# A change to a kernel

A Trainium2 kernel in raw Bass. Each change is traced through the code before it is run; then its result is given, and at the end why.

## The inputs

From the reference program:

~~~python
kernel_name = 'mk_cond_seq_d4_seqx_r8_79cba3'
~~~

The reference program's inputs, by name, type and shape:

~~~text
x: float32 [32, 128, 144]
cond_1152: float32 [32, 144]
L0_cond_P: float32 [144, 64]
L0_cond_W: float32 [2016, 144]
L0_cond_b: float32 [2016]
L1_cond_qkv_w: float32 [144, 432]
L1_cond_qkv_b: float32 [432]
L1_cond_proj_w: float32 [144, 144]
L1_cond_proj_b: float32 [144]
L1_cond_fc1_w: float32 [144, 576]
L1_cond_fc1_b: float32 [576]
L1_cond_fc2_w: float32 [576, 144]
L1_cond_fc2_b: float32 [144]
L1_cond_ada_w: float32 [144, 864]
L1_cond_ada_b: float32 [864]
L2_cond_g1: float32 [1]
L2_cond_g2: float32 [1]
L2_cond_qkv_w: float32 [432, 144]
L2_cond_qkv_b: float32 [432]
L2_cond_qg: float32 [1]
L2_cond_kg: float32 [1]
L2_cond_proj_w: float32 [144, 144]
L2_cond_proj_b: float32 [144]
L2_cond_fc1_w: float32 [576, 144]
L2_cond_fc1_b: float32 [576]
L2_cond_fc2_w: float32 [144, 576]
L2_cond_fc2_b: float32 [144]
L2_cond_ada_w: float32 [864, 144]
L2_cond_ada_b: float32 [864]
L3_cond_w_adaln: float32 [144, 864]
L3_cond_b_adaln: float32 [864]
L3_cond_w_qkv: float32 [144, 432]
L3_cond_b_qkv: float32 [432]
L3_cond_w_proj: float32 [144, 144]
L3_cond_b_proj: float32 [144]
L3_cond_w_gate: float32 [144, 4]
L3_cond_w1: float32 [4, 144, 576]
L3_cond_b1: float32 [4, 576]
L3_cond_w2: float32 [4, 576, 144]
L3_cond_b2: float32 [4, 144]
~~~

## The kernel

This version passes the check below. Parts that the changes do not touch are left out, as marked.

~~~python
from contextlib import ExitStack
import numpy as np
import concourse.bass as bass
from concourse import mybir
F32 = mybir.dt.float32
BF16 = mybir.dt.bfloat16
F32R = mybir.dt.float32r
ACT = mybir.ActivationFunctionType
ALU = mybir.AluOpType
AX = mybir.AxisListType
P = 128
B = 32
T = 128
D = 144
DT = D - P
H = 16
DH = D // H
HID = 4 * D
MT = 5
HL = HID - 4 * P
R = 64
E = 4
L = 3
G = 4
PAIRS = B // 2
# ... lines 26 to 28 left out
SM = DH ** -0.5
# ... lines 30 to 32 left out
SPLIT_QKV_W = [0, 3 * D, 3 * D]
MAIN_W = [QKV_W[l] + D + GATE_W[l] + EXPERTS[l] * 4 * D for l in range(L)]
TAIL_W = [QKV_W[l] + D + GATE_W[l] for l in range(L)]
# ... lines 36 to 42 stand in the diff
            return ctx.enter_context(nc.sbuf_tensor(name, shape, dt))
        def sem(name):
            return ctx.enter_context(nc.semaphore(name))
        bank = [ctx.enter_context(nc.psum_tensor(f"bank{i}", [P, 512], F32)) for i in range(8)]
        x_all = sb("x_all", [P, B, D])
        ident = sb("ident", [P, P])
        identb = sb("identb", [P, P], BF16)
        w_main = [sb(f"w_main{l}", [P, MAIN_W[l]]) for l in range(L)]
        w_tail = [sb(f"w_tail{l}", [DT + 1, TAIL_W[l]]) for l in range(L)]
        w_last = [sb(f"w_last{l}", [HL + 1, LAST_W[l]]) for l in range(L)]
        w_hi = [sb(f"w_hi{l}", [P, SPLIT_W[l]], F32R) for l in range(L)]
        w_lo = [sb(f"w_lo{l}", [P, SPLIT_W[l]], F32R) for l in range(L)]
        w_st = [sb(f"w_st{l}", [P, SPLIT_W[l]], F32R) for l in range(L)]
        mod = sb("mod", [P, L, 4, B])
        modt = sb("modt", [P, L, 4, B])
        mean_all = sb("mean_all", [P, B])
        rstd_all = sb("rstd_all", [P, B])
# ... lines 60 to 66 left out
        consts_in = sem("consts_in")
        w_in = [sem(f"w_in{l}") for l in range(L)]
        ones_ready = sem("ones_ready")
        gates_in = sem("gates_in")
# ... lines 71 to 78 left out
        with adapter:
            def asb(name, shape, dt=F32):
                return adapter.enter_context(nc.sbuf_tensor(name, shape, dt))
            qt = asb("qt", [P, D])
            u0 = asb("u0", [P, R])
            u1 = asb("u1", [DT, R])
            ex = asb("ex", [P, PAIRS, R])
            ey = asb("ey", [P, PAIRS, R])
            with ExitStack() as c:
# ... lines 88 to 122 left out
                with nc.Block() as block:
                    @block.sync
                    def _(sp):
# ... lines 126 to 147 left out
                    def _(act):
                        act.dma_start(sk0[:, :], t["skew"][0:P]).then_inc(skew_in, 16)
                        act.dma_start(sk1[:, :], t["skew"][P:]).then_inc(skew_in, 16)
                        act.wait_ge(cond_in, 16)
                        nc.scalar.activation(th[:, :], cond[:, :], ACT.Tanh, scale=0.5).then_inc(th_done, 1)
                        for l in range(L):
                            act.dma_start(w_main[l][:, :], t[f"main{l}"]).then_inc(w_in[l], 16)
                            act.dma_start(w_tail[l][:, :], t[f"tail{l}"]).then_inc(w_in[l], 16)
                            act.dma_start(w_last[l][:, :], t[f"last{l}"]).then_inc(w_in[l], 16)
                        for g in range(L * 2):
                            act.wait_ge(gate_mm, g + 1)
                            f = ACT.Tanh if g // 2 == 1 else ACT.Copy
                            nc.scalar.activation(gates[:, g, :], bank[2 + g // 3][0:B, (g % 3) * D:(g % 3 + 1) * D], f).then_inc(gate_ev, 1)
                        for n in range(0, 8, 2):
                            act.wait_ge(raw_mm, n + 1)
                            nc.scalar.copy(araw[:, n * 512:(n + 1) * 512], bank[4 + n % 4][0:B, :]).then_inc(raw_ev_act, 1)
                    @block.vector
                    def _(dve):
# ... lines 166 to 186 left out
                        nc.vector.scalar_tensor_tensor(out=ex[:, :, :], in0=ex[:, :, :], scalar=2.0 ** -DOUBLINGS,
                                                       in1=sign[:, :].unsqueeze(1).to_broadcast([P, PAIRS, R]), op0=ALU.mult, op1=ALU.mult).then_inc(mod_ev, 1)
                        dve.wait_ge(mod_ev, 9)
                    @block.tensor
                    def _(pe):
                        pe.wait_ge(sil_done, 1)
                        nc.tensor.transpose(bank[0][:, 0:B], sil[:, 0:P], ident[0:B, 0:B])
                        nc.tensor.transpose(bank[0][0:DT, B:2 * B], sil[:, P:D], ident[0:B, 0:B]).then_inc(sct_done, 1)
                        pe.wait_ge(sc_done, 2)
                        pe.wait_ge(ada_in, 64)
                        for l in range(L):
                            for w, col in enumerate((0, 1, 3, 4)):
# ... lines 199 to 202 left out
                                last = nc.tensor.matmul(bank[1][:, o:o + B], adat1[:, l, w, :], sc1[:, :], start=False, stop=True)
                        last.then_inc(ada_done, 1)
                        for g in range(L * 2):
# ... lines 206 to 210 left out
                            last = nc.tensor.matmul(bank[2 + g // 3][0:B, o:o + D], sc1[:, :], ada1[:, g // 2, col * D:(col + 1) * D], start=False, stop=True)
                            if g % 3 == 2:
                                last.then_inc(gate_mm, 3)
                        pe.wait_ge(skew_in, 32)
                        for n in range(8):
                            if n >= 4:
                                pe.wait_ge(raw_ev_dve if n % 2 else raw_ev_act, (n - 4) // 2 + 1)
# ... lines 218 to 223 stand in the diff
                def tsem(name):
                    return c.enter_context(nc.semaphore(name))
                vs = tsb("vs", [R, R, D])
# ... lines 227 to 241 left out
                with nc.Block() as block:
                    @block.sync
                    def _(sp):
                        for l in range(L):
                            sp.dma_start(w_raw[l][:, 0, :], t[f"split{l}"]).then_inc(w_in[l], 16)
                            sp.dma_start(w_raw[l][:, 1, :], t[f"stack{l}"]).then_inc(w_in[l], 16)
                    @block.gpsimd
                    def _(pool):
                        for k in range(R):
                            pool.wait_ge(nrm2_done, k + 1)
                            pool.wait_ge(ones_ready, 1)
                            nc.gpsimd.tensor_tensor(nrm, nrm2, phalf[0:R, :], ALU.pow).then_inc(nrm_done, 1)
                    @block.tensor
                    def _(pe):
                        for k in range(R):
                            pe.wait_ge(reduced, k + 1)
                            nc.tensor.matmul(bank[k % 2][0:R, 0:D], ident[0:R, k:k + 1].to_broadcast([R, R]), qa[:, :], start=True, stop=True).then_inc(row_done, 1)
                        pe.wait_ge(back, 2 * R + 3)
                        nc.tensor.transpose(bank[0][:, 0:R], qt[0:R, 0:P], ident[0:R, 0:R])
                        nc.tensor.transpose(bank[0][0:DT, R:2 * R], qt[0:R, P:D], ident[0:R, 0:R]).then_inc(ut_mm, 1)
                    @block.vector
                    def _(dve):
# ... lines 264 to 293 left out
                        nc.vector.memset(qt[:, :], 0.0).then_inc(back, 1)
                        dve.wait_ge(back, R + 1)
                        nc.vector.tensor_copy(qt[0:R, 0:R], ident[0:R, 0:R]).then_inc(back, 1)
                        for i in range(R):
                            k = R - 1 - i
                            dve.wait_ge(back, R + 2 + i)
                            nc.vector.tensor_tensor(junk[:, :], vs[:, k, :], qt[0:R, :], ALU.mult).then_inc(chain, 1)
# ... lines 301 to 305 left out
                            nc.vector.scalar_tensor_tensor(out=qt[0:R, :], in0=vs[:, k, :], scalar=coef, in1=qt[0:R, :], op0=ALU.mult, op1=ALU.add).then_inc(back, 1)
                        dve.wait_ge(back, 2 * R + 2)
                        nc.vector.tensor_copy(qt[R:P, :], qt[0:R, :]).then_inc(back, 1)
                        dve.wait_ge(ut_mm, 1)
# ... lines 310 to 315 stand in the diff
                def tsem(name):
                    return c.enter_context(nc.semaphore(name))
                a2, a4, a6, poly = (tsb(n, [P, PAIRS, R]) for n in ("a2", "a4", "a6", "poly"))
# ... lines 319 to 321 left out
                HALF = PAIRS // 2
# ... lines 323 to 326 left out
                with nc.Block() as block:
                    @block.scalar
                    def _(act):
                        for l in range(L):
                            act.wait_ge(w_in[l], W_LOADED)
                            nc.scalar.copy(w_hi[l][:, :], w_raw[l][:, 0, :]).then_inc(hi_done, 1)
                            nc.scalar.copy(w_st[l][:, :], w_raw[l][:, 1, :]).then_inc(hi_done, 1)
                    @block.gpsimd
                    def _(pool):
                        for l in range(L):
                            pool.wait_ge(hi_done, 2 * l + 2)
                            if l:
                                pool.wait_ge(lo_done, 3 * l)
                            nc.gpsimd.tensor_tensor(w_lo[l][:, :], w_raw[l][:, 0, :], w_hi[l][:, :], ALU.subtract).then_inc(lo_done, 1)
                            for i, r in enumerate((slice(32, 64), slice(96, 128))):
                                pool.wait_ge(lo_done, 3 * l + 1 + i)
                                nc.gpsimd.tensor_tensor(w_st[l][r, :], w_raw[l][r, 1, :], w_st[l][r, :], ALU.subtract).then_inc(lo_done, 1)
                        pool.wait_ge(lo_done, 3 * L)
                    @block.tensor
                    def _(pe):
                        def product(lhs, rhs, h, dst):
                            for q in range(HALF):
                                for half in range(2):
                                    rows = slice(half * R, (half + 1) * R)
                                    last = nc.tensor.matmul(bank[dst][rows, q * R:(q + 1) * R], lhs[rows, h * HALF + q, :], rhs[rows, h * HALF + q, :],
# ... lines 352 to 367 left out
                    def _(dve):
# ... lines 369 to 388 left out
                        for h in range(2):
                            dve.wait_ge(prod_done, 7 + h)
                            dve.wait_ge(term, 5)
                            nc.vector.tensor_tensor(halves(a4, h), halves(ex, h), bank[2 + h][:, :], ALU.subtract).then_inc(evac_done, 1)
                        dve.wait_ge(evac_done, 9)
                        nc.vector.tensor_tensor(ex[:, :, :], a2[:, :, :], a4[:, :, :], ALU.add).then_inc(evac_done, 1)
                        nc.vector.tensor_tensor(ey[:, :, :], a2[:, :, :], a4[:, :, :], ALU.subtract).then_inc(term, 1)
                        dve.wait_ge(term, 6)
                        for s in range(DOUBLINGS):
                            for h in range(2):
                                dve.wait_ge(prod_done, 8 + 4 * s + 2 * h + 2)
                                for m, b in ((ex, 0), (ey, 1)):
                                    if s == 0 and h == 0 and b == 0:
                                        dve.wait_ge(evac_done, 10)
                                    elif s:
                                        dve.wait_ge(evac_done, 10 + 4 * s - 4 + 2 * h + 1 + b)
# ... lines 405 to 410 stand in the diff
                def tsem(name):
                    return c.enter_context(nc.semaphore(name))
# ... lines 413 to 415 left out
                xt1 = tsb("xt1", [DT, 2, 2 * T])
# ... lines 417 to 428 left out
                with nc.Block() as block:
                    @block.gpsimd
                    def _(pool):
                        def stage(q, u):
                            nc.gpsimd.tensor_copy(xc[:, u, :, :], x_all[:, bass.ds(q * 2, 2), :]).then_inc(staged, 1)
                            nc.gpsimd.tensor_copy(yc[:, u, :], ey[:, q, :]).then_inc(staged, 1)
                        stage(0, 0)
                        stage(1, 1)
                        with nc.gpsimd.Fori(1, PAIRS // 2) as i:
                            for u in range(2):
                                pool.wait_ge(ones_ready, 1)
                                pool.wait_ge(x_done, i * 2 - 1 + u)
                                stage(i * 2 + u, u)
                    @block.tensor
                    def _(pe):
                        with nc.tensor.Fori(0, PAIRS // 2) as i:
                            for u in range(2):
# ... lines 446 to 449 left out
                                for s in range(2):
                                    last = nc.tensor.transpose(bank[1][0:DT, s * T:(s + 1) * T], xc[:, u, s, P:D], ident[:, :])
# ... lines 452 to 457 left out
                                for s in range(2):
                                    h = slice(s * R, (s + 1) * R)
                                    nc.tensor.matmul(bank[2][h, 0:T], u0[:, :], xt0[:, u, s * T:(s + 1) * T], start=True, stop=False)
                                    last = nc.tensor.matmul(bank[2][h, 0:T], u1[:, :], xt1[:, u, s * T:(s + 1) * T], start=False, stop=True)
                                last.then_inc(z_mm, 1)
                                pe.wait_ge(z_done, n + 1)
                                for s in range(2):
                                    h = slice(s * R, (s + 1) * R)
                                    last = nc.tensor.matmul(bank[4 + s][:, 0:D], zt[h, u, :], bm[h, u, :], start=True, stop=True)
                                last.then_inc(rot_mm, 1)
                    @block.scalar
                    def _(act):
                        with nc.scalar.Fori(0, PAIRS // 2) as i:
                            for u in range(2):
                                n = i * 2 + u
                                act.wait_ge(z_mm, n + 1)
                                nc.scalar.copy(zt[:, u, :], bank[2][:, 0:T])
                                nc.scalar.copy(bm[:, u, :], bank[3][:, 0:D]).then_inc(z_done, 1)
                    @block.vector
                    def _(dve):
                        with nc.vector.Fori(0, PAIRS // 2) as i:
                            for u in range(2):
# ... lines 480 to 482 left out
                                nc.vector.tensor_copy(xt1[:, u, :], bank[1][0:DT, 0:2 * T]).then_inc(xt_done, 1)
                                dve.wait_ge(rot_mm, n + 1)
                                for s in range(2):
                                    seq = n * 2 + s
                                    last = nc.vector.tensor_tensor(x_all[:, seq, :], xc[:, u, s, :], bank[4 + s][:, 0:D], ALU.add)
                                last.then_inc(x_done, 1)
                                dve.wait_ge(ones_ready, 1)
                                dve.wait_ge(x_done, n + 1)
                                nc.vector.bn_stats(stats[:, 0, :], x_all[:, n * 2, :])
                                nc.vector.bn_stats(stats[:, 1, :], x_all[:, n * 2 + 1, :]).then_inc(st_done, 1)
# ... lines 493 to 497 left out
                                nc.vector.tensor_copy(mean_all[:, bass.ds(n * 2, 2)], aggr[:, :, 0])
                                nc.vector.tensor_scalar(var_all[:, bass.ds(n * 2, 2)], aggr[:, :, 1], 1e-6, None, ALU.add).then_inc(rs_done, 1)
                        dve.wait_ge(rs_done, PAIRS)
        gate_all = sb("gate_all", [P, 2, B, D])
        with nc.Block() as block:
            @block.sync
            def _(sp):
                load_gates(sp, 0)
                load_gates(sp, 1)
            @block.gpsimd
# ... lines 508 to 513 stand in the diff
                dve.wait_ge(ms, count + 1)
                nc.vector.tensor_scalar(var_all[:, bass.ds(b, 1)], both[:, 1:2], 1e-24 / D, None, ALU.max).then_inc(done, 1)
            else:
                nc.vector.tensor_copy(mean_all[:, bass.ds(b, 1)], both[:, 0:1])
                nc.vector.tensor_scalar(var_all[:, bass.ds(b, 1)], both[:, 1:2], 1e-6, None, ALU.add).then_inc(done, 1)
        with ExitStack() as c:
            def tsb(name, shape, dt=F32):
                return c.enter_context(nc.sbuf_tensor(name, shape, dt))
            turned = nc.dram_tensor("turned", [B, H, T, DH], F32, kind="Internal").ap()
            hn = tsb("h_hn", [P, 2, D])
            ht0 = tsb("h_ht0", [P, 2, T])
            ht1 = tsb("h_ht1", [DT + 1, 2, T])
            qkv = tsb("h_qkv", [P, 2, 3 * D])
            qk_prod = tsb("h_qk_prod", [P, H, H, DH])
            score = tsb("h_score", [P, 2, H, H])
            top = tsb("h_top", [P, H])
            prob = tsb("h_prob", [P, 2, H, H])
            rsum = tsb("h_rsum", [P, 2, H])
            pv_prod = tsb("h_pv_prod", [P, 2, H, H, DH])
            out_h = tsb("h_out", [P, 2, D])
            y = tsb("h_y", [P, 2, D])
            at0 = tsb("h_at0", [P, 2, T])
            at1 = tsb("h_at1", [DT + 1, 2, T])
            upd = tsb("h_upd", [P, 2, D])
            names = ("set hn_done ht_mm ht_done qkv_mm qkv_done qk_done score_done max_done sub_done exp_done sum_done rsum_done pv_done "
                     "pvsum_mm out_done turn_out turn_in y_mm y_done proj_mm upd_done x_new stat_done aggr_done var_new rstd_new").split()
            S = {k: sem("h_" + k) for k in names}
            b_tp, b_mm, b_sum, b_ty, b_pj = bank[0:5]
            def drive(eng, step):
                step(-1, 1, middle=False, sums=False, last=False)
                step(0, 0, sums=False, last=False)
                step(1, 1, last=False)
# ... lines 546 to 551 left out
                step(B - 1, 1, front=False)
                step(B, 0, front=False, middle=False)
                step(B + 1, 1, front=False, middle=False, sums=False)
            with nc.Block() as block:
                @block.tensor
# ... lines 557 to 566 stand in the diff
                                pe.wait_ge(S["out_done"], b - 1)
# ... lines 568 to 606 stand in the diff
                    def step(b, u, front=True, middle=True, sums=True, last=True):
                        w = 1 - u
                        if middle:
                            pool.wait_ge(S["exp_done"], b + 1)
                            if sums and last:
                                pool.wait_ge(S["pvsum_mm"], b - 1)
                            nc.gpsimd.tensor_tensor(pv_prod[:, u, :, :, :], prob[:, u, :, :].rearrange("p h k -> p k h").unsqueeze(3).to_broadcast([P, H, H, DH]),
                                                    qkv[:, u, 2 * D:3 * D].rearrange("p (k d) -> p k d", d=DH).unsqueeze(2).to_broadcast([P, H, H, DH]), ALU.mult).then_inc(S["pv_done"], 1)
                        if last:
                            pool.wait_ge(S["var_new"], b - 1)
                            nc.gpsimd.tensor_tensor(rstd_all[:, bass.ds(b - 2, 1)], var_all[:, bass.ds(b - 2, 1)], mhalf[:, :], ALU.pow).then_inc(S["rstd_new"], 1)
                    drive(nc.gpsimd, step)
                    pool.wait_ge(S["rstd_new"], B)
                @block.sync
                def _(sp):
                    def step(b, u, front=True, middle=True, sums=True, last=True):
                        if not sums:
                            return
                        w = 1 - u
                        sp.wait_ge(S["out_done"], b)
                        sp.dma_start(turned[b - 1].rearrange("h t d -> t h d"), out_h[:, w, :].rearrange("p (h d) -> p h d", d=DH)).then_inc(S["turn_out"], 16)
                        sp.wait_ge(S["turn_out"], b * 16)
                        sp.dma_start(y[:, w, :], turned[b - 1].rearrange("h t d -> (h t d)").rearrange("(p q) -> p q", q=D)).then_inc(S["turn_in"], 16)
                    drive(nc.sync, step)
                @block.vector
                def _(dve):
                    def step(b, u, front=True, middle=True, sums=True, last=True):
                        w = 1 - u
                        nb = b + 1
                        if front:
                            nc.vector.tensor_scalar(hn[:, w, :], x_all[:, nb, :], mean_all[:, bass.ds(nb, 1)], rstd_all[:, bass.ds(nb, 1)], ALU.subtract, ALU.mult).then_inc(S["hn_done"], 1)
                        if middle:
                            dve.wait_ge(S["qkv_done"], b + 1)
                            heads = qkv[:, u, :].rearrange("p (s h d) -> p s h d", s=3, d=DH)
                            nc.vector.tensor_tensor(qk_prod[:, :, :, :], heads[:, 0].unsqueeze(2).to_broadcast([P, H, H, DH]),
                                                    heads[:, 1].unsqueeze(1).to_broadcast([P, H, H, DH]), ALU.mult).then_inc(S["qk_done"], 1)
                        if front:
                            dve.wait_ge(S["ht_mm"], b + 2)
                            nc.vector.tensor_scalar(ht0[:, w, :], b_tp[:, 0:T], mod[:, 0, 1, bass.ds(nb, 1)], mod[:, 0, 0, bass.ds(nb, 1)], ALU.mult, ALU.add).then_inc(S["ht_done"], 1)
                            nc.vector.tensor_scalar(ht1[0:DT, w, :], b_tp[0:DT, T:2 * T], modt[0:DT, 0, 1, bass.ds(nb, 1)], modt[0:DT, 0, 0, bass.ds(nb, 1)], ALU.mult, ALU.add).then_inc(S["ht_done"], 1)
                        if middle:
                            dve.wait_ge(S["qk_done"], b + 1)
                            nc.vector.tensor_reduce(score[:, u, :, :], qk_prod[:, :, :, :], AX.X, ALU.add).then_inc(S["score_done"], 1)
                            dve.wait_ge(S["score_done"], b + 1)
# ... lines 651 to 663 stand in the diff
                            nc.vector.tensor_tensor(upd[:, u, :], b_pj[:, 0:D], gate_all[:, 0, pb, :], ALU.mult).then_inc(S["upd_done"], 1)
                            dve.wait_ge(S["upd_done"], b - 1)
                            nc.vector.tensor_tensor(x_all[:, pb, :], x_all[:, pb, :], upd[:, u, :], ALU.add).then_inc(S["x_new"], 1)
                            dve.wait_ge(ones_ready, 1)
                            dve.wait_ge(S["x_new"], b - 1)
                            nc.vector.bn_stats(stats[:, u, :], x_all[:, pb, :]).then_inc(S["stat_done"], 1)
                            dve.wait_ge(ones_ready, 1)
                            dve.wait_ge(S["stat_done"], b - 1)
# ... lines 672 to 677 stand in the diff
                            dve.wait_ge(S["sum_done"], b + 1)
                            nc.vector.reciprocal(rsum[:, u, :], rsum[:, u, :]).then_inc(S["rsum_done"], 1)
                    nc.vector.memset(ht1[:, :, :], 1.0).then_inc(S["set"], 1)
                    nc.vector.memset(at1[:, :, :], 1.0).then_inc(S["set"], 1)
                    dve.wait_ge(S["set"], 2)
# ... lines 683 to 688 stand in the diff
        S = {k: sem("a_" + k) for k in names}
        bank_hs = [bank[0:2], bank[2:4]]
        b_t, b_mm, b_tp, b_ov = bank[4], bank[5], bank[6], bank[7]
# ... lines 692 to 694 left out
        def attention(l):
            with ExitStack() as c:
# ... lines 697 to 717 left out
                rsum = tsb(f"a{l}_rsum", [P, H])
                at = tsb(f"a{l}_at", [P, 2, D])
                at0 = tsb(f"a{l}_at0", [P, T])
                at1 = tsb(f"a{l}_at1", [DT + 1, T])
                upd = tsb(f"a{l}_upd", [P, 2, D])
                with nc.Block() as block:
                    @block.vector
                    def _(dve):
                        nc.vector.memset(hn_st[:, :, :, :], 0.0).then_inc(S["set_done"], 1)
                        nc.vector.memset(at1[:, :], 1.0).then_inc(S["set_done"], 1)
                        nc.vector.memset(va[:, :, :, :], 0.0).then_inc(S["set_done"], 1)
                        nc.vector.memset(stack[:, :, :, :], 0.0).then_inc(S["set_done"], 1)
                        for s in range(2):
                            nc.vector.tensor_scalar(gq[:, s * H:(s + 1) * H], gain[:, 2 + s:3 + s].to_broadcast([P, H]), DH ** 0.5, None, ALU.mult).then_inc(S["set_done"], 1)
                        dve.wait_ge(S["set_done"], 8 * (l - 1) + 6)
                        nc.vector.memset(va[:, :, :, DH:DH + 1], 1.0).then_inc(S["set_done"], 1)
                        nc.vector.memset(stack[:, 2, :, PIECES * DH:PIECES * DH + 2], 1.0).then_inc(S["set_done"], 1)
                        dve.wait_ge(S["set_done"], 8 * l)
# ... lines 736 to 756 left out
                with nc.Block() as block:
                    @block.sync
                    def _(sp):
                        load_gates(sp, 2 * l + 1)
                    @block.tensor
                    def _(pe):
# ... lines 763 to 809 left out
                                nc.tensor.matmul(b_mm[:, 0:3 * D], hi[:, 1, :], w_st[l][:, wq], start=False, stop=True).then_inc(S["qkv_mm"], 1)
# ... lines 811 to 851 left out
                                nc.tensor.matmul(b_mm[:, 0:D], at1[:, :], wp1, start=False, stop=True).then_inc(S["proj_mm"], 1)
                        drive(nc.tensor, step)
                    @block.scalar
                    def _(act):
# ... lines 856 to 912 left out
                    def _(pool):
# ... lines 914 to 939 left out
                    def _(dve):
# ... lines 941 to 954 left out
                                nc.vector.tensor_scalar(ht[:, 0, :], b_t[:, 0:T], mod[:, l, 1, bass.ds(b + 2, 1)], mod[:, l, 0, bass.ds(b + 2, 1)], ALU.mult, ALU.add).then_inc(S["ht_done"], 1)
                                nc.vector.tensor_scalar(ht[:, 1, :], b_t[:, T:2 * T], modt[:, l, 1, bass.ds(b + 2, 1)], modt[:, l, 0, bass.ds(b + 2, 1)], ALU.mult, ALU.add).then_inc(S["ht_done"], 1)
# ... lines 957 to 1002 left out
                                nc.vector.tensor_tensor(upd[:, u, :], b_mm[:, 0:D], gate_all[:, 0, b - 2, :], ALU.mult).then_inc(S["upd_done"], 1)
# ... lines 1004 to 1018 left out
        def mlp(l):
            experts = E if l == 2 else 1
# ... lines 1021 to 1027 left out
            with ExitStack() as c:
# ... lines 1029 to 1051 left out
                def drive(eng, step):
# ... lines 1053 to 1060 left out
                    step(groups - 1, 1, second=False, front=False)
                    step(groups, 0, second=False, front=False, products=False)
                def width(m):
                    return P if m < MT - 1 else HL
                with nc.Block() as block:
                    @block.tensor
                    def _(pe):
                        def step(g, u, second=True, front=True, products=True, stats_of_last=True):
                            n = g + base
                            w = 1 - u
                            def fc1(e):
                                for m in range(MT):
# ... lines 1073 to 1079 stand in the diff
                                    nc.tensor.matmul(dst, w_hi[l][:, c], hi[:, u, 0, :], start=True, stop=False)
                                    nc.tensor.matmul(dst, w_lo[l][:, c], hi[:, u, 0, :], start=False, stop=False)
# ... lines 1082 to 1090 stand in the diff
                                        wt = w_main[l][:, off2 + (e * 4 + m) * D:off2 + (e * 4 + m + 1) * D] if m < MT - 1 else w_last[l][:, e * D:(e + 1) * D]
                                        mm = nc.tensor.matmul(b_fc2[s // 2][:, (s % 2) * D:(s % 2 + 1) * D], hid[0:k, e % 2 if experts > 1 else u, m, s * T:(s + 1) * T], wt,
                                                              start=(m == 0), stop=(m == MT - 1))
                                    if s % 2:
                                        mm.then_inc(S["fc2_mm"], 1)
                            def transposes():
                                pe.wait_ge(S["hn_done"], n * 2 * G + 6 * G)
                                if front:
                                    pe.wait_ge(S["h_done"], n * 2 * G + 4 * G)
                                for s in range(G):
                                    nc.tensor.transpose(b_h0[:, s * T:(s + 1) * T], hn[:, s, 0:P], ident[:, :])
                                for s in range(G):
                                    if s == 0 and l == 2 and front:
                                        pe.wait_ge(S["lg_done"], n + 2)
                                    mm = nc.tensor.transpose(b_h1[:, s * T:(s + 1) * T], hn_st[:, s, :, :].rearrange("p c f -> p (c f)"), ident[:, :])
                                mm.then_inc(S["h_mm"], 1)
                            def logits():
                                pe.wait_ge(S["set"], 2)
                                pe.wait_ge(S["h_done"], n * 2 * G + 4 * G)
                                for s in range(G):
                                    nc.tensor.matmul(b_lg[:, s * E:(s + 1) * E], h[:, 0, s * T:(s + 1) * T], w_main[2][:, off_gate:off2], start=True, stop=False)
                                    mm = nc.tensor.matmul(b_lg[:, s * E:(s + 1) * E], h[0:DT + 1, 1, s * T:(s + 1) * T], w_tail[2][:, off_gate:off2], start=False, stop=True)
                                mm.then_inc(S["lg_mm"], 1)
                            if products:
                                pe.wait_ge(S["lo_done"], 2 * n + 2)
                                fc1(0)
                                if experts > 1:
                                    fc1(1)
                            if front and l == 2:
                                logits()
                            if products and experts > 1:
# ... lines 1122 to 1125 left out
                            if products and experts > 1:
                                fc2(1)
                                fc1(3)
# ... lines 1129 to 1134 stand in the diff
                            return b_fc1[j]
                        drive(nc.tensor, step)
                    @block.scalar
                    def _(act):
                        def step(g, u, second=True, front=True, products=True, stats_of_last=True):
                            n = g + base
                            w = 1 - u
                            def high_parts():
                                act.wait_ge(S["h_done"], n * 2 * G + 4 * G)
                                nc.scalar.copy(hi[:, w, :, :], h[:, :, :]).then_inc(S["hi_done"], 1)
                            def routes():
                                act.wait_ge(S["route"], n + 2)
                                nc.scalar.activation(wts[:, w, :, :], lg[:, :, :], ACT.Exp).then_inc(S["exp_done"], 1)
                            if products:
                                for e in range(experts):
                                    for m in range(MT):
                                        tile = (n * experts + e) * MT + m
                                        j = (u * experts * MT + e * MT + m) % 4 if (2 * experts * MT) % 4 == 0 else (u * 2 + m) % 4
                                        if m == 0:
                                            if experts > 1 and (not isinstance(n, int) or n * experts + e >= 2):
                                                act.wait_ge(S["set"], 2)
                                                act.wait_ge(S["fc2_mm"], (n * experts + e) * 2 - 2)
# ... lines 1157 to 1159 left out
                                        nc.scalar.activation(hid[0:width(m), e % 2 if experts > 1 else u, m, :], b_fc1[j][0:width(m), :], gelu).then_inc(S["gelu_done"], 1)
# ... lines 1161 to 1170 left out
                    def _(pool):
                        def step(g, u, second=True, front=True, products=True, stats_of_last=True):
                            n = g + base
                            w = 1 - u
                            if front:
                                pool.wait_ge(S["hi_done"], n + 2)
                                nc.gpsimd.tensor_tensor(lo[:, w, :], h[:, 0, :], hi[:, w, 0, :], ALU.subtract).then_inc(S["lo_done"], 1)
                                pool.wait_ge(S["lo_done"], 2 * n + 3)
                                low = slice(2 * 32, P)
                                nc.gpsimd.tensor_tensor(hi[low, w, 1, :], h[low, 1, :], hi[low, w, 1, :], ALU.subtract).then_inc(S["lo_done"], 1)
                                pool.wait_ge(S["lo_done"], 2 * n + 4)
                            if stats_of_last and l < 2:
                                pool.wait_ge(S["var_new"], n * G)
                                nc.gpsimd.tensor_tensor(rstd_all[:, bass.ds((g - 1) * G, G)], var_all[:, bass.ds((g - 1) * G, G)], mhalf[:, :].to_broadcast([P, G]), ALU.pow).then_inc(S["rstd_new"], 1)
                        drive(nc.gpsimd, step)
                        if l < 2:
                            pool.wait_ge(S["rstd_new"], base + groups)
                    @block.sync
                    def _(sp):
                        if l < 2:
                            load_gates(sp, phase + 1)
                        else:
                            def step(g, u, second=True, front=True, products=True, stats_of_last=True):
                                n = g + base
                                if products:
                                    sp.wait_ge(S["x_new"], n + 1)
                                    sp.dma_start(t["out"][bass.ds(g * G, G)].rearrange("b t d -> t b d"), x_all[:, bass.ds(g * G, G), :]).then_inc(S["stored"], 16)
                            drive(nc.sync, step)
                            sp.wait_ge(S["stored"], groups * 16)
                    @block.vector
                    def _(dve):
                        def step(g, u, second=True, front=True, products=True, stats_of_last=True):
# ... lines 1203 to 1288 left out
                            if products:
                                take(experts - 1)
                                xs = x_all[:, bass.ds(g * G, G), :]
                                dve.wait_ge(S["upd_done"], (n * experts + experts) * 2)
                                if experts > 1:
# ... lines 1294 to 1296 left out
                        nc.vector.memset(hn_st[:, :, :, :], 0.0).then_inc(S["set"], 1)
                        nc.vector.memset(hid[:, :, MT - 1, :], 1.0).then_inc(S["set"], 1)
                        if l == 2:
                            nc.vector.memset(below[:, :, :], 0.0).then_inc(S["set"], 1)
                            dve.wait_ge(S["set"], 3)
                            for e in range(1, E):
                                nc.vector.memset(below[:, e, 0:e], 1.0).then_inc(S["set"], 1)
                            dve.wait_ge(S["set"], 3 + E - 1)
                        else:
                            dve.wait_ge(S["set"], 2 + 2 * (l == 1))
                        drive(nc.vector, step)
                        if l == 2:
# ... lines 1309 to 1318 stand in the diff
        return np.concatenate([w, b[None]], 0)
    def fc2(w, b):
        main = w[:4 * P].reshape(4, P, D).transpose(1, 0, 2).reshape(P, 4 * D)
# ... lines 1322 to 1342 left out
    for l in range(L):
        for w, col in enumerate((0, 1, 3, 4)):
            last = np.zeros((D + 1, DT + 1), np.float32)
# ... lines 1346 to 1349 left out
    for l, (qkv, proj, fc1, f2) in enumerate((
        (wb(x["L1_cond_qkv_w"], x["L1_cond_qkv_b"]), wb(x["L1_cond_proj_w"], x["L1_cond_proj_b"]),
         [wb(x["L1_cond_fc1_w"], x["L1_cond_fc1_b"])], [fc2(x["L1_cond_fc2_w"], x["L1_cond_fc2_b"])]),
        (wb(x["L2_cond_qkv_w"].T, x["L2_cond_qkv_b"]), wb(x["L2_cond_proj_w"].T, x["L2_cond_proj_b"]),
         [wb(x["L2_cond_fc1_w"].T, x["L2_cond_fc1_b"])], [fc2(x["L2_cond_fc2_w"].T, x["L2_cond_fc2_b"])]),
        (wb(x["L3_cond_w_qkv"], x["L3_cond_b_qkv"]), wb(x["L3_cond_w_proj"], x["L3_cond_b_proj"]),
# ... lines 1356 to 1376 left out
~~~

## The check

Each version is built for the chip and then run in the instruction-level simulator with its race detector on. The run must end, and the outputs must be finite and agree with the reference within bounds. A version can fail by a data race, a semaphore race, a deadlock, NaN or inf, wrong values, a read of memory that it has not written, or a refusal by the build. The simulator fills memory that was never written with NaN and refuses most reads of bytes that still belong to an earlier tile.

## Change 1, to the kernel above

~~~diff
--- before.py
+++ after.py
@@ -36,7 +36,7 @@
 SPLIT_W = [SPLIT_QKV_W[l] + EXPERTS[l] * HID for l in range(L)]
 LAST_W = [D, D, E * D]
 W_LOADED = 5 * 16
-def program(nc, t):
+def program(nc, t, stop=99):
     ctx = ExitStack()
     with ctx:
         def sb(name, shape, dt=F32):
@@ -218,6 +218,16 @@
                             nc.tensor.matmul(bank[4 + n % 4][0:B, :], sc0[:, :], sk0[:, n * 512:(n + 1) * 512], start=True, stop=False)
                             nc.tensor.matmul(bank[4 + n % 4][0:B, :], sc1[:, :], sk1[:, n * 512:(n + 1) * 512], start=False, stop=True).then_inc(raw_mm, 1)
             w_raw = [asb(f"w_raw{l}", [P, 2, SPLIT_W[l]]) for l in range(L)]
+            if stop == 0:
+                with nc.Block() as block:
+                    @block.sync
+                    def _(sp):
+                        sp.dma_start(t["dbg"][0:P, 0:PAIRS * R], ex[:, :, :].rearrange("p a b -> p (a b)")).then_inc(consts_in, 16)
+                        sp.dma_start(t["dbg"][0:P, 2048:2048 + L * 4 * B], mod[:, :, :, :].rearrange("p a b c -> p (a b c)")).then_inc(consts_in, 16)
+                        sp.wait_ge(consts_in, 16 * 10)
+                        for l in range(L):
+                            sp.wait_ge(w_in[l], W_LOADED)
+                return
             with ExitStack() as c:
                 def tsb(name, shape, dt=F32):
                     return c.enter_context(nc.sbuf_tensor(name, shape, dt))
@@ -310,6 +320,16 @@
                         nc.vector.tensor_copy(u0[:, :], bank[0][:, 0:R]).then_inc(ut_mm, 1)
                         nc.vector.tensor_copy(u1[:, :], bank[0][0:DT, R:2 * R]).then_inc(ut_mm, 1)
                         dve.wait_ge(ut_mm, 3)
+            if stop == 1:
+                with nc.Block() as block:
+                    @block.sync
+                    def _(sp):
+                        sp.dma_start(t["dbg"][0:P, 0:D], qt[:, :]).then_inc(consts_in, 16)
+                        sp.dma_start(t["dbg"][0:P, 256:256 + R], u0[:, :]).then_inc(consts_in, 16)
+                        sp.wait_ge(consts_in, 16 * 10)
+                        for l in range(L):
+                            sp.wait_ge(w_in[l], W_LOADED)
+                return
             with ExitStack() as c:
                 def tsb(name, shape, dt=F32):
                     return c.enter_context(nc.sbuf_tensor(name, shape, dt))
@@ -405,6 +425,16 @@
                                     nc.vector.scalar_tensor_tensor(out=halves(m, h), in0=halves(m, h), scalar=2.0, in1=bank[4 * (s % 2) + 2 * h + b][:, :],
                                                                    op0=ALU.mult, op1=ALU.add).then_inc(evac_done, 1)
                         dve.wait_ge(evac_done, 10 + 4 * DOUBLINGS)
+            if stop == 2:
+                with nc.Block() as block:
+                    @block.sync
+                    def _(sp):
+                        sp.dma_start(t["dbg"][0:P, 0:PAIRS * R], ex[:, :, :].rearrange("p a b -> p (a b)")).then_inc(consts_in, 16)
+                        sp.dma_start(t["dbg"][0:P, PAIRS * R:2 * PAIRS * R], ey[:, :, :].rearrange("p a b -> p (a b)")).then_inc(consts_in, 16)
+                        sp.wait_ge(consts_in, 16 * 10)
+                        for l in range(L):
+                            sp.wait_ge(w_in[l], W_LOADED)
+                return
             with ExitStack() as c:
                 def tsb(name, shape, dt=F32):
                     return c.enter_context(nc.sbuf_tensor(name, shape, dt))
@@ -508,6 +538,17 @@
             def _(pool):
                 nc.gpsimd.tensor_tensor(rstd_all[:, :], var_all[:, :], mhalf[:, :].to_broadcast([P, B]), ALU.pow).then_inc(ones_ready, 1)
                 pool.wait_ge(ones_ready, 6)
+        if stop == 3:
+            with nc.Block() as block:
+                @block.sync
+                def _(sp):
+                    sp.dma_start(t["out"].rearrange("b t d -> t b d"), x_all[:, :, :]).then_inc(consts_in, 16)
+                    sp.dma_start(t["dbg"][0:P, 0:B], mean_all[:, :]).then_inc(consts_in, 16)
+                    sp.dma_start(t["dbg"][0:P, B:2 * B], rstd_all[:, :]).then_inc(consts_in, 16)
+                    sp.wait_ge(consts_in, 16 * 11)
+                    for l in range(L):
+                        sp.wait_ge(w_in[l], W_LOADED)
+            return
         def variance(dve, rms, both, b, done, ms, count):
             if rms:
                 nc.vector.scalar_tensor_tensor(out=both[:, 1:2], in0=both[:, 0:1], scalar=both[:, 0:1], in1=both[:, 1:2], op0=ALU.mult, op1=ALU.add).then_inc(ms, 1)
@@ -557,10 +598,27 @@
                 def _(pe):
                     def step(b, u, front=True, middle=True, sums=True, last=True):
                         w = 1 - u
+                        if last:
+                            pe.wait_ge(S["turn_in"], (b - 1) * 16)
+                            nc.tensor.transpose(b_ty[:, 0:T], y[:, u, 0:P], ident[:, :])
+                            nc.tensor.transpose(b_ty[0:DT, T:2 * T], y[:, u, P:D], ident[:, :]).then_inc(S["y_mm"], 1)
                         if front:
                             pe.wait_ge(S["hn_done"], b + 2)
                             nc.tensor.transpose(b_tp[:, 0:T], hn[:, w, 0:P], ident[:, :])
                             nc.tensor.transpose(b_tp[0:DT, T:2 * T], hn[:, w, P:D], ident[:, :]).then_inc(S["ht_mm"], 1)
+                        if last:
+                            pe.wait_ge(S["y_done"], b * 2 - 2)
+                            if not isinstance(b, int) or b > 2:
+                                pe.wait_ge(S["upd_done"], b - 2)
+                            nc.tensor.matmul(b_pj[:, 0:D], at0[:, u, :], w_main[0][:, 3 * D:4 * D], start=True, stop=False)
+                            nc.tensor.matmul(b_pj[:, 0:D], at1[:, u, :], w_tail[0][:, 3 * D:4 * D], start=False, stop=True).then_inc(S["proj_mm"], 1)
+                        if front:
+                            pe.wait_ge(S["set"], 2)
+                            pe.wait_ge(S["ht_done"], b * 2 + 4)
+                            if middle:
+                                pe.wait_ge(S["qkv_done"], b + 1)
+                            nc.tensor.matmul(b_mm[:, 0:3 * D], ht0[:, w, :], w_main[0][:, 0:3 * D], start=True, stop=False)
+                            nc.tensor.matmul(b_mm[:, 0:3 * D], ht1[:, w, :], w_tail[0][:, 0:3 * D], start=False, stop=True).then_inc(S["qkv_mm"], 1)
                         if sums:
                             pe.wait_ge(S["pv_done"], b)
                             if last:
@@ -568,39 +626,24 @@
                             for k in range(H):
                                 mm = nc.tensor.matmul(b_sum[:, 0:D], ident[:, :], pv_prod[:, w, k, :, :].rearrange("p h d -> p (h d)"), start=(k == 0), stop=(k == H - 1))
                             mm.then_inc(S["pvsum_mm"], 1)
-                        if last:
-                            pe.wait_ge(S["turn_in"], (b - 1) * 16)
-                            nc.tensor.transpose(b_ty[:, 0:T], y[:, u, 0:P], ident[:, :])
-                            nc.tensor.transpose(b_ty[0:DT, T:2 * T], y[:, u, P:D], ident[:, :]).then_inc(S["y_mm"], 1)
-                        if front:
-                            pe.wait_ge(S["set"], 2)
-                            pe.wait_ge(S["ht_done"], b * 2 + 4)
-                            if middle:
-                                pe.wait_ge(S["qkv_done"], b + 1)
-                            nc.tensor.matmul(b_mm[:, 0:3 * D], ht0[:, w, :], w_main[0][:, 0:3 * D], start=True, stop=False)
-                            nc.tensor.matmul(b_mm[:, 0:3 * D], ht1[:, w, :], w_tail[0][:, 0:3 * D], start=False, stop=True).then_inc(S["qkv_mm"], 1)
-                        if last:
-                            pe.wait_ge(S["y_done"], b * 2 - 2)
-                            if not isinstance(b, int) or b > 2:
-                                pe.wait_ge(S["upd_done"], b - 2)
-                            nc.tensor.matmul(b_pj[:, 0:D], at0[:, u, :], w_main[0][:, 3 * D:4 * D], start=True, stop=False)
-                            nc.tensor.matmul(b_pj[:, 0:D], at1[:, u, :], w_tail[0][:, 3 * D:4 * D], start=False, stop=True).then_inc(S["proj_mm"], 1)
                     pe.wait_ge(w_in[0], W_LOADED)
                     drive(nc.tensor, step)
                 @block.scalar
                 def _(act):
                     def step(b, u, front=True, middle=True, sums=True, last=True):
                         w = 1 - u
-                        if middle:
-                            act.wait_ge(S["sub_done"], b + 1)
-                            nc.scalar.activation(prob[:, u, :, :], score[:, u, :, :], ACT.Exp, scale=SM).then_inc(S["exp_done"], 1)
-                        if front:
-                            act.wait_ge(S["qkv_mm"], b + 2)
-                            nc.scalar.copy(qkv[:, w, :], b_mm[:, 0:3 * D]).then_inc(S["qkv_done"], 1)
                         if last:
                             act.wait_ge(S["y_mm"], b - 1)
                             nc.scalar.copy(at0[:, u, :], b_ty[:, 0:T]).then_inc(S["y_done"], 1)
                             nc.scalar.copy(at1[0:DT, u, :], b_ty[0:DT, T:2 * T]).then_inc(S["y_done"], 1)
+                        if front:
+                            if sums:
+                                act.wait_ge(S["pv_done"], b)
+                            act.wait_ge(S["qkv_mm"], b + 2)
+                            nc.scalar.copy(qkv[:, w, :], b_mm[:, 0:3 * D]).then_inc(S["qkv_done"], 1)
+                        if middle:
+                            act.wait_ge(S["sub_done"], b + 1)
+                            nc.scalar.activation(prob[:, u, :, :], score[:, u, :, :], ACT.Exp, scale=SM).then_inc(S["exp_done"], 1)
                     drive(nc.scalar, step)
                 @block.gpsimd
                 def _(pool):
@@ -651,13 +694,6 @@
                             nc.vector.tensor_reduce(top[:, :], score[:, u, :, :], AX.X, ALU.max).then_inc(S["max_done"], 1)
                             dve.wait_ge(S["max_done"], b + 1)
                             nc.vector.tensor_tensor(score[:, u, :, :], score[:, u, :, :], top[:, :].unsqueeze(2).to_broadcast([P, H, H]), ALU.subtract).then_inc(S["sub_done"], 1)
-                        if sums:
-                            dve.wait_ge(S["rsum_done"], b)
-                            dve.wait_ge(S["pvsum_mm"], b)
-                            if last:
-                                dve.wait_ge(S["turn_out"], (b - 1) * 16)
-                            nc.vector.tensor_tensor(out_h[:, w, :].rearrange("p (h d) -> p h d", d=DH), b_sum[:, 0:D].rearrange("p (h d) -> p h d", d=DH),
-                                                    rsum[:, w, :].unsqueeze(2).to_broadcast([P, H, DH]), ALU.mult).then_inc(S["out_done"], 1)
                         if last:
                             pb = b - 2
                             dve.wait_ge(S["proj_mm"], b - 1)
@@ -672,6 +708,13 @@
                             nc.vector.bn_aggr(aggr[:, u, :], stats[:, u, :]).then_inc(S["aggr_done"], 1)
                             dve.wait_ge(S["aggr_done"], b - 1)
                             variance(dve, False, aggr[:, u], pb, S["var_new"], None, b - 2)
+                        if sums:
+                            dve.wait_ge(S["rsum_done"], b)
+                            dve.wait_ge(S["pvsum_mm"], b)
+                            if last:
+                                dve.wait_ge(S["turn_out"], (b - 1) * 16)
+                            nc.vector.tensor_tensor(out_h[:, w, :].rearrange("p (h d) -> p h d", d=DH), b_sum[:, 0:D].rearrange("p (h d) -> p h d", d=DH),
+                                                    rsum[:, w, :].unsqueeze(2).to_broadcast([P, H, DH]), ALU.mult).then_inc(S["out_done"], 1)
                         if middle:
                             dve.wait_ge(S["exp_done"], b + 1)
                             nc.vector.tensor_reduce(rsum[:, u, :], prob[:, u, :, :], AX.X, ALU.add).then_inc(S["sum_done"], 1)
@@ -683,6 +726,17 @@
                     drive(nc.vector, step)
                     dve.wait_ge(S["var_new"], B)
                     dve.wait_ge(S["rsum_done"], B)
+        if stop == 4:
+            with nc.Block() as block:
+                @block.sync
+                def _(sp):
+                    sp.dma_start(t["out"].rearrange("b t d -> t b d"), x_all[:, :, :]).then_inc(consts_in, 16)
+                    sp.dma_start(t["dbg"][0:P, 0:B], mean_all[:, :]).then_inc(consts_in, 16)
+                    sp.dma_start(t["dbg"][0:P, B:2 * B], rstd_all[:, :]).then_inc(consts_in, 16)
+                    sp.wait_ge(consts_in, 16 * 11)
+                    for l in range(L):
+                        sp.wait_ge(w_in[l], W_LOADED)
+            return
         names = ("hn_done ht_mm ht_done qkv_mm qkv_done square_done ssum_done rq_done qkn_done high_done va_done rest_done "
                  "midp_done low_done hi_done lo_done qs_mm qs_done ks_mm ks_done s_mm max_done neg_done q2_mm q2_done st_mm exp_done "
                  "pv_mm ot_done back_mm rsum_done at_done at_mm at_ev proj_mm upd_done x_new stat_done aggr_done var_new rstd_new ms_done set_done").split()
@@ -1073,7 +1127,7 @@
                                     t_done = (n * experts + e) * MT + m
                                     if not isinstance(n, int) or t_done >= 4:
                                         pe.wait_ge(S["set"], 2)
-                                        pe.wait_ge(S["gelu_done"], t_done - 3)
+                                        pe.wait_ge(S["gelu_done"], t_done - 3 + WARM)
                                     o = off1 + e * HID + m * P
                                     dst = b_fc1_of(t_done_mod(g, u, e, m))[0:width(m), :]
                                     c = slice(o, o + width(m))
@@ -1082,9 +1136,9 @@
                                     nc.tensor.matmul(dst, w_hi[l][:, c], lo[:, u, :], start=False, stop=False)
                                     nc.tensor.matmul(dst, w_st[l][:, c], hi[:, u, 1, :], start=False, stop=True).then_inc(S["fc1_mm"], 1)
                             def fc2(e):
-                                pe.wait_ge(S["gelu_done"], (n * experts + e + 1) * MT)
+                                pe.wait_ge(S["gelu_done"], (n * experts + e + 1) * MT + WARM)
                                 if not isinstance(n, int) or n or e:
-                                    pe.wait_ge(S["upd_done"], (n * experts + e) * 2)
+                                    pe.wait_ge(S["upd_done"], (n * experts + e) * 2 + WARM2)
                                 for s in range(G):
                                     for m in range(MT):
                                         k = P if m < MT - 1 else HL + 1
@@ -1129,6 +1183,7 @@
                                 fc2(2)
                             if products:
                                 fc2(experts - 1)
+                        WARM = WARM2 = 0
                         def t_done_mod(g, u, e, m):
                             return (u * experts * MT + e * MT + m) % 4 if (2 * experts * MT) % 4 == 0 else (u * 2 + m) % 4
                         def b_fc1_of(j):
@@ -1309,10 +1364,29 @@
                             dve.wait_ge(S["x_new"], groups)
                         else:
                             dve.wait_ge(S["var_new"], base * G + B)
+        def store_all(extra):
+            with nc.Block() as block:
+                @block.sync
+                def _(sp):
+                    sp.dma_start(t["out"].rearrange("b t d -> t b d"), x_all[:, :, :]).then_inc(consts_in, 16)
+                    sp.dma_start(t["dbg"][0:P, 0:B], mean_all[:, :]).then_inc(consts_in, 16)
+                    sp.dma_start(t["dbg"][0:P, B:2 * B], rstd_all[:, :]).then_inc(consts_in, 16)
+                    sp.wait_ge(consts_in, 16 * 11)
+                    sp.wait_ge(gates_in, 16 * extra)
+                    for l in range(L):
+                        sp.wait_ge(w_in[l], W_LOADED)
         mlp(0)
+        if stop == 5:
+            return store_all(3)
         attention(1)
+        if stop == 6:
+            return store_all(4)
         mlp(1)
+        if stop == 7:
+            return store_all(5)
         attention(2)
+        if stop == 8:
+            return store_all(6)
         mlp(2)
 def lay_out(x):
     def wb(w, b):
~~~

### Trace

1. The hunks in order.
- `def program(nc, t, stop=99)`: a Python parameter.
- Blocks under `if stop == 0` to `if stop == 4`: DMAs to `t["dbg"]` or `t["out"]`, waits on `consts_in` and `w_in`, then `return`.
- First-layer tensor `step`: the groups become y transposes (`b_ty`), front transposes (`b_tp`), projection (`b_pj`), qkv (`b_mm`), sums (`b_sum`).
- Scalar `step`: order last, front, middle; new wait `pv_done >= b`, guarded by `sums`.
- Vector `step`: the `out_h` group moves below the `last` group.
- `mlp`: `+ WARM` and `+ WARM2` in three waits, and `WARM = WARM2 = 0`.
- `store_all(extra)` and `if stop == 5..8` returns.

2. Do the stop blocks emit anything? With `stop` at 99 none of the nine tests is true, so neither the DMAs nor the waits exist, and `t["dbg"]` is not looked up. `store_all` is only defined. The call of `program` is among the lines left out; nothing printed passes a stop. This closes on the default.

3. Are the WARM names bound? `fc1` and `fc2` sit inside `step`, inside `_(pe)`. The assignment stands at the level of `def step`, before `drive(nc.tensor, step)`, so the closure finds 0. The wait values are unchanged.

4. Stage counts in the reordered layer. Step b handles batch b+1 in front, b in middle, b-1 in sums and b-2 in last. `drive` gives -1 (front), 0 (front, middle), 1 (no last), full steps, 31 (no front), 32 (sums, last) and 33 (last). After step b the totals are `hn_done` b+2, `ht_done` 2b+4, `qkv_done` b+2, `exp_done` and `pv_done` b+1, `pvsum_mm` and `out_done` b, `y_mm` b-1, `y_done` 2b-2, and `proj_mm` and `upd_done` b-1.

5. Does the new order deadlock? Full step b=2:
- Tensor waits `turn_in >= 16`. That needs `out_done >= 1`, from vector step 1, which needs `pvsum_mm >= 1` from tensor step 1 and `rsum_done >= 1` from vector step 0. Both are earlier.
- Front transposes need `hn_done >= 4`, the first operation of vector step 2.
- Projection needs `y_done >= 2`. Scalar step 2 now begins with `y_mm >= 1`, just issued. Its preceding exp needed `sub_done >= 2` from vector step 1.
- qkv needs `ht_done >= 8`: vector step 2 passes `qkv_done >= 3` (scalar step 1) and `ht_mm >= 4`. It also needs `qkv_done >= 3`.
- Sums need `pv_done >= 2`, from pool step 1 fed by scalar step 1's exp, and `out_done >= 1`.

6. The other engines in that trip. Scalar's front waits `pv_done >= 2` (pool step 1) and `qkv_mm >= 4`; its exp waits `sub_done >= 3`, which vector reaches before its last group. Vector then waits `proj_mm >= 1`, already issued ahead of qkv on tensor, then `pvsum_mm >= 2`, then `exp_done >= 3`. Pool step 1 ran without the `pvsum_mm` wait, its `last` being false. Every wait points to an earlier step or to an earlier group in this step, and no cycle appears. A middle trip, b=10, has the same shape: `turn_in` 144 from sync step 9, `y_done` 18, `upd_done` 8, `pv_done` 10.

7. Tail. Step 31: no front; tensor waits `turn_in` 480, `y_done` 60, `upd_done` 29, `pv_done` 31. Step 32: `turn_in` 496, `y_done` 62, `upd_done` 30, `pv_done` 32, `out_done` 31; vector does `proj_mm >= 31`, then `pvsum_mm >= 32`. Step 33: `turn_in` 512, supplied by sync step 32. All totals are reached.

8. Can scalar overwrite `qkv[:, w]` under pool's read? Sums used to precede qkv on tensor, so `qkv_mm` implied `pv_done`. That implication is gone. At b=1 the copy puts batch 2 in slot 0 while pool may read batch 0 there. The added `act.wait_ge(S["pv_done"], b)` waits for 1, precisely batch 0; at b=10 it waits for 10, batch 9. At b=0 `sums` is false and slot 1 has no earlier batch. Vector's `qk_prod` read is covered, since vector waited `qk_done >= b` in step b-1 before the `ht_done` that gates `qkv_mm`.

9. Does `prob[:, u]` stay protected now that exp comes last on scalar? Exp of batch b needs pool done with batch b-2, that is `pv_done >= b-1`; the front wait of b gives more. At b=31 there is no front, so the newest wait is step 30's `pv_done >= 30`, which covers batch 29, the previous owner of slot 1. The vector row sum of b-2 was waited through `sum_done` before the later `sub_done`.

10. `pv_prod` and `b_sum`. Pool step b waits `pvsum_mm >= b-1`, the sums of batch b-2 in the same slot. Tensor waits `out_done >= b-1` before overwriting `b_sum`; step 1 is the first user. The `out_done` wait moved with its block.

11. `y`, `b_ty`, `at0` and `at1`. Sync writes `y[:, w]` in step b only after `out_done >= b`, hence `pvsum_mm >= b`. The transposes of the old slot were in tensor step b-1, and tensor had waited there for the `y_done` that follows their `y_mm`. `b_ty` in step b overwrites what scalar read in step b-1; `y_done >= 2b-4` was waited there before the projection. `at0[:, u]` was last read by the projection of step b-2; the Trainium skill's TensorE page states matmuls complete in program order, so `y_mm` of step b follows it.

12. Could a later DMA meet `turn_in >= (b-1)*16` early? Batch b-1's y load needs `out_done >= b`, hence sums of tensor step b, which now come after this wait. No other increment can fill it. `turn_out >= (b-1)*16` on vector likewise precedes the `out_done` that releases the next store.

13. Remaining banks. `b_pj`: `upd_done >= b-2` covers vector's read in step b-1, and b=2 is the first use. `b_mm`: `qkv_done >= b+1` covers scalar's previous copy, including b=0. `b_tp`: tensor waited `ht_done >= 2b+2` in step b-1. These are different banks, so no collision between the moved groups follows.

14. Vector order. `out_h` reads `rsum[:, w]`, waited by `rsum_done >= b`; the row sum later in the step writes slot u. Slot w is rewritten a step later, after a `pvsum_mm` that followed `out_done >= b`. The last group's `x_all[:, pb, :]`, `stats`, `aggr` and `variance` share no bytes with `out_h`. The ones row of `at1` is covered by `set >= 2` in step -1, well before the first projection.

15. Weighing. The riskiest new overlap is scalar's `qkv` copy against pool's `pv_prod` read, closed by `act.wait_ge(S["pv_done"], b)`. No deadlock cycle or unguarded slot turned up; the loop in `drive` is partly unseen, but its printed ends fit these counts. The forecast is a pass.

Verdict before the run: it passes the check (chance of passing: 90 in 100).

### Result

The version passed the check.

## Why change 1 passed

A near version failed with a data race:

~~~text
RaceCondition: Single-core race (core 0)
WRITE(h_qkv) without proper synchronization with prior op READ(h_qkv) which is Pool instruction #112, but this WRITE is only synchronized with Pool instructions through #111.
Prior Instruction I-4426 :  PL TensorTensor wait:S[h_exp_done]>=1 out=[dt.float32@h_pv_prod_set:[[4608, 128], [1, 2304]]] in=[dt.float32@h_prob_set:[[512, 128], [1, 16], [16, 16], [0, 9]], dt.float32@h_qkv_set+288:[[864, 128], [9, 16], [0, 16], [1, 9]]] op=AluOpType.mult  update:S[h_pv_done]++1
Current Instruction I-4357 : ACT TensorCopy wait:S[h_qkv_mm]>=3 out=[dt.float32@h_qkv_set:[[864, 128], [1, 432]]] in=[dt.float32@bank1_set:[[512, 128], [1, 432]]]  update:S[h_qkv_done]++1
~~~

From that version to this one:

~~~diff
--- before.py
+++ after.py
@@ -637,10 +637,12 @@
                             nc.scalar.copy(at0[:, u, :], b_ty[:, 0:T]).then_inc(S["y_done"], 1)
                             nc.scalar.copy(at1[0:DT, u, :], b_ty[0:DT, T:2 * T]).then_inc(S["y_done"], 1)
+                        if front:
+                            if sums:
+                                act.wait_ge(S["pv_done"], b)
+                            act.wait_ge(S["qkv_mm"], b + 2)
+                            nc.scalar.copy(qkv[:, w, :], b_mm[:, 0:3 * D]).then_inc(S["qkv_done"], 1)
                         if middle:
                             act.wait_ge(S["sub_done"], b + 1)
                             nc.scalar.activation(prob[:, u, :, :], score[:, u, :, :], ACT.Exp, scale=SM).then_inc(S["exp_done"], 1)
-                        if front:
-                            act.wait_ge(S["qkv_mm"], b + 2)
-                            nc.scalar.copy(qkv[:, w, :], b_mm[:, 0:3 * D]).then_inc(S["qkv_done"], 1)
                     drive(nc.scalar, step)
                 @block.gpsimd
~~~

The riskiest place is scalar's copy into `qkv[:, w, :]`. The old tensor order put sums, with `pe.wait_ge(S["pv_done"], b)`, ahead of the qkv matmuls. A met `qkv_mm` therefore implied that Pool had finished reading the slot. The change issues the qkv matmuls before sums, so that implication is gone. Scalar now waits itself: `act.wait_ge(S["pv_done"], b)`, ahead of `act.wait_ge(S["qkv_mm"], b + 2)`.

The near version lacks that wait. Its message names ACT I-4357, writing `h_qkv` at offset 0 after `h_qkv_mm` >= 3. That is b = 1, batch 2, slot 0. The prior access is Pool I-4426, reading `h_qkv_set+288` after `h_exp_done` >= 1, which is batch 0 in the same slot. The write was "only synchronized with Pool instructions through #111", while the read is #112. At b = 1 the new wait is `pv_done` >= 1, the increment carried by I-4426 itself.

The later diff also moves the copy ahead of the exp. The code gives that move no part in ordering the copy after the read; the move alone was not run. The deciding rule comes from the code and the message: a write to a reused slot must wait for the other engine's last read of it.

On a chip. No chip run of this version is shown, and a pass in the simulator leaves that open.

The trace in hindsight. The forecast was right, and step 8 decided it: it found the lost `qkv_mm` implication and closed it with `pv_done` >= 1 at b = 1, the very pair in the message.



The recounts agree: `turn_in` 144, `y_done` 18 and `upd_done` 8 at b = 10; `turn_in` 480, 496 and 512 in the tail; `pv_done` >= 30 at step 30 covering batch 29.

Step 2 rested on the default of `stop`, since the call is left out. Steps 4 to 7 and 15 rested on partly unseen lines of `drive`. The pass settles both for this run, and the deadlock question of steps 5 to 7 in the simulator.

To carry over. When matmuls are moved ahead of a group that held a wait, list which other engines relied on that wait through the matmuls' semaphore. For each double-buffered slot they overwrite, check that the writer still waits for the last reader, directly or through a semaphore that implies it.
